# Layer with local-plus-global attention and a capacity-limited top-two mixture of experts

A Trainium2 kernel in raw Bass, and a series of changes to it. Each change is traced through the code, then its result is given.

The kernel runs three stages, each built from blocks of engine programs ordered by semaphores. Stage 1 loops over batches: it normalises rows, routes each token to two experts, scatters the rows into `xg_dram` by indirect DMA, and runs the shared feed-forward. Stage 2 loops over experts in pairs with double-buffered rows, weights and outputs; scalar fills `eo[i]`, and gpsimd stores it to `eo_dram` on `eo_stored[i]`. Stage 3 loops over batches and head groups for attention, while gpsimd gathers expert rows from `eo_dram` and vector joins both results with the residual held in `x_fin`. Sync stores `o_fin` for each batch and then loads the next `x_fin`.

## The inputs

The reference program's inputs, by name, type and shape:

~~~text
L0_attn_x: float32 [8, 512, 128]
L0_attn_norm_w: float32 [128]
L0_attn_w_q: float32 [128, 1024]
L0_attn_w_k: float32 [128, 1024]
L0_attn_w_v: float32 [128, 1024]
L0_attn_w_out: float32 [1024, 128]
L0_attn_scorer_w: float32 [128, 1]
L0_attn_scorer_b: float32 [1]
L0_ffn_router_w: float32 [8, 128]
L0_ffn_rg: float32 [8, 128, 512]
L0_ffn_ru: float32 [8, 128, 512]
L0_ffn_rd: float32 [8, 512, 128]
L0_ffn_sg: float32 [128, 1024]
L0_ffn_su: float32 [128, 1024]
L0_ffn_sd: float32 [1024, 128]
~~~

## The kernel

This version passes the check below. Parts that the changes do not touch are left out, as marked.

~~~python
import concourse.bass as bass
from concourse import mybir
from contextlib import ExitStack
def recurrent_layer(nc, x, norm_w, w_q, w_k, w_v, w_out, scorer_w, scorer_b, router_wT,
                    rg, ru, rd, sg, su, sd, out):
    F32, BF16, U32 = mybir.dt.float32, mybir.dt.bfloat16, mybir.dt.uint32
    ALU, ACT, AX = mybir.AluOpType, mybir.ActivationFunctionType, mybir.AxisListType
    B, S, D = x.shape
    P = 128
    W = S // P
    T = B * S
    H, HD = w_q.shape[1] // 64, 64
    HG = 4
    G = H // HG
    NG = 32
    KEYS = P + NG
    E, _, FR = rg.shape
    FS = sg.shape[1]
    RB, SB = FR // P, FS // P
    CAP = max(int(1.25 * T / E), 1)
    CT = CAP // P
    HALF = CAP // 2
    SLOTS = E * CAP
    HOME = (0, 2, 1, 3)
    NEG = -1e30
    BIG = 3e38
    EPS_LN, EPS_ATT, EPS_FFN = 1e-5, 1e-6, 1.1920929e-07
    DMA = 16
    ctx = ExitStack()
    def sb(name, shape, dt=F32):
        return ctx.enter_context(nc.sbuf_tensor(name, shape, dt))
    def sem(name):
        return ctx.enter_context(nc.semaphore(name))
    def wait(eng, s, value):
        if not isinstance(value, int) or value > 0:
            eng.wait_ge(s, value)
    def settle(eng):
        eng.nop(nofuse=True)
    class Chain:
# ... lines 40 to 43 left out
        def link(self, instruction):
            self.n += 1
            instruction.then_inc(self.s, 1)
            self.eng.wait_ge(self.s, self.base + self.n)
        def done(self):
            assert self.n == self.per, (self.n, self.per)
    x_rows = x.rearrange("b (w p) d -> b p w d", p=P)
    out_rows = out.rearrange("b (w p) d -> b p w d", p=P)
    with ctx:
        xg_dram = nc.dram_tensor("xg_dram", [SLOTS + 2 * W * P, D], F32, kind="Internal").ap()
        eo_dram = nc.dram_tensor("eo_dram", [SLOTS + 2 * W * P, D], F32, kind="Internal").ap()
        vg_dram = nc.dram_tensor("vg_dram", [B * NG, H * HD], F32, kind="Internal").ap()
# ... lines 56 to 62 left out
        pow_m = sb("pow_m", [P, 2 * W])
        zeros = sb("zeros", [P, D])
        onesr = sb("onesr", [B, S])
        bias_s = sb("bias_s", [P, 1])
# ... lines 67 to 71 left out
        wq = sb("wq", [D, H * HD])
        wk = sb("wk", [D, H * HD])
        wv = sb("wv", [D, H * HD])
        wo = sb("wo", [P, G, 2, D])
        dest_all = sb("dest_all", [P, B, 2, W], U32)
        valid_all = sb("valid_all", [P, B, 2, W])
        dlog_all = sb("dlog_all", [P, B, W])
        score_all = sb("score_all", [P, B, W])
        r1_all = sb("r1_all", [P, B, W])
        maskb = sb("maskb", [P, W, KEYS])
        bank = [ctx.enter_context(nc.psum_tensor(f"bank{i}", [P, 512], F32)) for i in range(8)]
        wge = [sb(f"wge{i}", [D, FR]) for i in range(2)]
        wue = [sb(f"wue{i}", [D, FR]) for i in range(2)]
        wde = [sb(f"wde{i}", [P, RB, D]) for i in range(2)]
        we_loaded = sem("we_loaded")
        wattn_loaded = sem("wattn_loaded")
        wout_loaded = sem("wout_loaded")
        eo_zeroed = sem("eo_zeroed")
        scattered = sem("scattered")
        consts = sem("consts")
        def load_expert(sp, e, i):
            sp.dma_start(wge[i][:], rg[e]).then_inc(we_loaded, DMA)
            sp.dma_start(wue[i][:], ru[e]).then_inc(we_loaded, DMA)
            sp.dma_start(wde[i][:], rd[e].rearrange("(j p) d -> p j d", p=P)).then_inc(we_loaded, DMA)
        def stage1(s1):
            def sb(name, shape, dt=F32):
                return s1.enter_context(nc.sbuf_tensor(name, shape, dt))
            def sem(name):
                return s1.enter_context(nc.semaphore(name))
            x_st = sb("x_st", [P, W, D])
            xn_st = sb("xn_st", [P, W, D])
            h_st = sb("h_st", [P, W, D])
            xn_sc = sb("xn_sc", [P, W, D])
            xnT = sb("xnT", [D, S])
            wsg = sb("wsg", [D, FS])
# ... lines 107 to 145 left out
            dn_done, ffn_saved = sem("dn_done"), sem("ffn_saved")
            lnc, rtc, pc = sem("lnc"), sem("rtc"), sem("pc")
            block = s1.enter_context(nc.Block())
            @block.sync
            def _(sp):
                sp.dma_start(x_st[:], x_rows[0]).then_inc(x_loaded, DMA)
                sp.dma_start(rs9[:, 0:E], router_wT).then_inc(small_loaded, DMA)
                sp.dma_start(rs9[:, E:E + 1], scorer_w).then_inc(small_loaded, DMA)
                sp.dma_start(normw[:], norm_w.rearrange("(d a) -> d a", a=1)).then_inc(small_loaded, DMA)
                sp.dma_start(bias_s[:], scorer_b.rearrange("(a b) -> a b", a=1).to_broadcast([P, 1]))\
                    .then_inc(small_loaded, DMA)
                sp.dma_start(wsg[:], sg).then_inc(wffn_loaded, DMA)
                sp.dma_start(wsu[:], su).then_inc(wffn_loaded, DMA)
                sp.dma_start(wsd[:], sd.rearrange("(j p) d -> p j d", p=P)).then_inc(wffn_loaded, DMA)
                sp.wait_ge(consts, 1)
                sp.dma_start(xg_dram[0:SLOTS, :].rearrange("(t p) d -> p t d", p=P),
                             zeros[:].unsqueeze(1).to_broadcast([P, SLOTS // P, D])).then_inc(xg_zeroed, DMA)
                sp.dma_start(eo_dram[SLOTS:SLOTS + 2 * W * P, :].rearrange("(t p) d -> p t d", p=P),
                             zeros[:].unsqueeze(1).to_broadcast([P, 2 * W, D])).then_inc(eo_zeroed, DMA)
                with sp.Fori(1, B) as b:
                    sp.wait_ge(xn_ready, b * 1)
                    sp.dma_start(x_st[:], x_rows[b]).then_inc(x_loaded, DMA)
                load_expert(sp, 0, 0)
                load_expert(sp, 1, 1)
                for w_sb, w_dram in ((wq, w_q), (wk, w_k), (wv, w_v)):
                    sp.dma_start(w_sb[:], w_dram).then_inc(wattn_loaded, DMA)
                for c in range(HG):
                    for f in range(2):
                        src = w_out.rearrange("(g j f q) d -> j f q g d", j=HG, f=2, q=32)[HOME[c], f]
                        sp.dma_start(wo[32 * c:32 * c + 32, :, f, :], src).then_inc(wout_loaded, DMA)
            @block.gpsimd
            def _(pool):
                n = [0]
                def link(i):
                    n[0] += 1
                    i.then_inc(pc, 1)
                    pool.wait_ge(pc, n[0])
                link(pool.memset(zeros[:], 0.0))
                pool.memset(pow_m[:], -0.5).then_inc(consts, 1)
                link(pool.affine_select(out=ident[:], in_=zeros[:], compare_op=ALU.not_equal, fill=1.0,
                                        base=0, pattern=[[-1, P]], channel_multiplier=1))
                link(pool.memset(ones_bf[:], 1.0))
                link(pool.affine_select(out=before[:], in_=ones_bf[:], compare_op=ALU.is_gt, fill=0.0,
                                        base=0, pattern=[[1, P]], channel_multiplier=-1))
                link(pool.iota(iota_e[:], pattern=[[1, E]], base=0, channel_multiplier=0,
                               allow_small_or_imprecise_dtypes=True))
                link(pool.iota(iota_g[:], pattern=[[1, NG]], base=1, channel_multiplier=0,
                               allow_small_or_imprecise_dtypes=True))
                link(pool.iota(trash[:], pattern=[[W * P, 2], [P, W]], base=SLOTS, channel_multiplier=1,
                               allow_small_or_imprecise_dtypes=True))
                link(pool.memset(own[:], 1.0))
                link(pool.affine_select(out=own[:], in_=own[:], compare_op=ALU.is_ge, fill=0.0,
                                        base=0, pattern=[[-32, HG], [0, 32]], channel_multiplier=1))
                link(pool.affine_select(out=own[:], in_=own[:], compare_op=ALU.is_ge, fill=0.0,
                                        base=31, pattern=[[32, HG], [0, 32]], channel_multiplier=-1))
                link(pool.memset(onesr[:], 1.0))
                link(pool.memset(maskb[:], 0.0))
# ... lines 203 to 205 left out
                def norm_help(b):
                    pool.wait_ge(var_ready, b * 2 + 1)
                    pool.tensor_tensor(yv[:, 0, :], var[:, 0, :], pow_m[:, 0:W], ALU.pow).then_inc(pow_ready, 1)
                    pool.wait_ge(var_ready, b * 2 + 2)
                    pool.tensor_tensor(yv[:].rearrange("p a w -> p (a w)"), var[:].rearrange("p a w -> p (a w)"),
                                       pow_m[:], ALU.pow).then_inc(pow_ready, 1)
                    pool.wait_ge(xn_ready, b * 1 + 1)
                    wait(pool, th_done, b * 1)
                    pool.tensor_tensor(h_st[:], xn_st[:], r12[:, 0, :].unsqueeze(2).to_broadcast([P, W, D]),
                                       ALU.mult).then_inc(h_ready, 1)
                    pool.tensor_copy(r1_all[:, b, :], r12[:, 0, :])
                    pool.tensor_copy(xn_all[:, b, :, :], xn_st[:]).then_inc(xn_saved, 1)
                def scatter(b):
                    wait(pool, scattered, b * (2 * W * DMA))
                    pool.wait_ge(xn_saved, b * 1 + 1)
                    pool.tensor_copy(xn_sc[:], xn_all[:, b, :, :]).then_inc(xsc_ready, 1)
                    pool.wait_ge(dest_ready, b * 1 + 1)
                    pool.tensor_copy(dest_all[:, b, :, :], dest_st[:]).then_inc(dest_saved, 1)
                    pool.wait_ge(xsc_ready, b * 1 + 1)
                    settle(pool)
                    for w in range(W):
                        for k in range(2):
                            pool.indirect_dma_start(
                                out=xg_dram, out_offset=bass.IndirectOffsetOnAxis(ap=dest_st[:, k, w:w + 1], axis=0),
                                in_=xn_sc[:, w, :], in_offset=None).then_inc(scattered, DMA)
                def body(b, last=False):
                    if not last:
                        norm_help(b + 1)
                    scatter(b)
                norm_help(0)
                pool.wait_ge(xg_zeroed, DMA)
                body(0)
                with pool.Fori(1, B - 1) as b:
                    body(b)
                body(B - 1, last=True)
            @block.vector
            def _(dve):
                ln = Chain(dve, lnc, 13)
                rt = Chain(dve, rtc, 11)
                def root(v, y, t):
                    ln.link(dve.tensor_tensor(t, y, y, ALU.mult))
                    ln.link(dve.tensor_tensor(t, t, v, ALU.mult))
                    ln.link(dve.tensor_scalar(t, t, -0.5, 1.5, ALU.mult, ALU.add))
                def ln_a(b):
                    ln.round(b)
                    dve.wait_ge(x_loaded, b * DMA + DMA)
                    for w in range(W):
                        i = dve.bn_stats(st6[:, w, :], x_st[:, w, :])
                    ln.link(i)
                    settle(dve)
                    for w in range(W):
                        i = dve.bn_aggr(mv[:, w, :], st6[:, w, :])
                    ln.link(i)
                    dve.tensor_scalar(var[:, 0, :], mv[:, :, 1], EPS_LN, None, ALU.add).then_inc(var_ready, 1)
                def ln_b(b):
                    dve.wait_ge(pow_ready, b * 2 + 1)
                    dve.wait_ge(var_ready, b * 2 + 1)
                    root(var[:, 0, :], yv[:, 0, :], t1[:, 0, :])
                    ln.link(dve.tensor_tensor(rstd[:], yv[:, 0, :], t1[:, 0, :], ALU.mult))
                    ln.link(dve.tensor_tensor(t1[:, 1, :], rstd[:], rstd[:], ALU.mult))
                    ln.link(dve.tensor_tensor(t1[:, 1, :], t1[:, 1, :], mv[:, :, 1], ALU.mult))
                    ln.link(dve.tensor_scalar(var[:, 0, :], t1[:, 1, :], EPS_ATT, None, ALU.add))
                    dve.tensor_scalar(var[:, 1, :], t1[:, 1, :], EPS_FFN, None, ALU.add).then_inc(var_ready, 1)
                def ln_c(b):
                    dve.wait_ge(pow_ready, b * 2 + 2)
                    dve.wait_ge(var_ready, b * 2 + 2)
                    root(var[:], yv[:], t1[:])
# ... lines 273 to 281 left out
                def route_a(b):
                    rt.round(b)
                    dve.wait_ge(lg_done, b * 1 + 1)
                    dve.tensor_tensor(lgs[:], lgv[:, :, 0:E], r12[:, 1, :].unsqueeze(2).to_broadcast([P, W, E]),
                                      ALU.mult)
                    rt.link(dve.tensor_tensor(sct[:], lgv[:, :, E], r12[:, 0, :], ALU.mult))
# ... lines 288 to 290 left out
                    rt.link(i)
                    settle(dve)
                    for w in range(W):
                        i = dve.max_index(ix8[:, w, :], mx8[:, w, :], lgs[:, w, :])
# ... lines 295 to 297 left out
                    for k in range(2):
                        i = dve.tensor_tensor(oh[:, k, :, :], iota_e[:].unsqueeze(1).to_broadcast([P, W, E]),
                                              ixf[:, k, :].unsqueeze(2).to_broadcast([P, W, E]), ALU.is_equal)
                    rt.link(i)
                    dve.tensor_tensor(msk[:], oh[:, 0, :, :], oh[:, 1, :, :], ALU.add).then_inc(mask_ready, 1)
                def route_b(b):
                    dve.wait_ge(pref_done, b * 1 + 1)
                    dve.tensor_tensor(pos[:], pref, carry[:].unsqueeze(1).to_broadcast([P, W, E]), ALU.add)
                    rt.link(dve.tensor_reduce(tsum[:], tot.rearrange("p w e -> p e w"), AX.X, ALU.add))
                    dve.tensor_tensor(carry[:], carry[:], tsum[:], ALU.add).then_inc(pref_read, 1)
# ... lines 308 to 345 left out
                body(0)
                with dve.Fori(1, B - 1) as b:
                    body(b)
                body(B - 1, last=True)
            @block.scalar
            def _(act):
                def save_shared(b):
                    act.wait_ge(dn_done, b * SB + SB)
                    act.activation(ffn_all[:, b, :, :].rearrange("p w d -> p (w d)"), down[:], ACT.Copy)\
                        .then_inc(ffn_saved, 1)
                def body(b, first=False):
                    act.wait_ge(tx_done, b * 1 + 1)
                    wait(act, gu_done, b * SB)
                    act.activation(xnT[:], tx[0][:], ACT.Copy).then_inc(xnT_ready, 1)
                    if not first:
                        save_shared(b - 1)
                    for j in range(SB):
                        n = b * SB + j
                        act.wait_ge(gu_done, n + 1)
                        wait(act, act_ready, n - 1)
                        act.activation(sil[:, j % 2, :], gate[j % 2][:], ACT.Silu).then_inc(silu_done, 1)
                body(0, first=True)
                with act.Fori(1, B) as b:
                    body(b)
                save_shared(B - 1)
            @block.tensor
            def _(pe):
# ... lines 373 to 419 left out
                body(0, first=True)
                with pe.Fori(1, B) as b:
                    body(b)
                down_part(B - 1, SB - 1)
        def stage2(s2):
            def sb(name, shape, dt=F32):
                return s2.enter_context(nc.sbuf_tensor(name, shape, dt))
            def sem(name):
                return s2.enter_context(nc.semaphore(name))
            xgr = [sb(f"xgr{i}", [P, CT, D]) for i in range(2)]
            xgT = [sb(f"xgT{i}", [D, CAP]) for i in range(2)]
            acte = [sb(f"acte{i}", [P, RB, CAP]) for i in range(2)]
            sile = sb("sile", [P, 2, HALF])
            eo = [sb(f"eo{i}", [P, CT, D]) for i in range(2)]
            gate, up, tb, dn = bank[0:2], bank[2:4], bank[4:6], bank[6:8]
            STEPS = 2 * RB
            xgr_loaded = [sem(f"xgr_loaded{i}") for i in range(2)]
            w2_loaded = [sem(f"w2_loaded{i}") for i in range(2)]
            eo_stored = [sem(f"eo_stored{i}") for i in range(2)]
            xt_done, xgT_ready, egu_done, esilu_done = sem("xt_done"), sem("xgT_ready"), sem("egu_done"), sem("esilu_done")
            eact_ready, edn_done, eo_saved = sem("eact_ready"), sem("edn_done"), sem("eo_saved")
            block = s2.enter_context(nc.Block())
            @block.sync
            def _(sp):
                def rows(e, i):
                    sp.dma_start(xgr[i][:], xg_dram[bass.ds(e * CAP, CAP), :].rearrange("(s p) d -> p s d", p=P))\
                        .then_inc(xgr_loaded[i], DMA)
                sp.wait_ge(scattered, B * 2 * W * DMA)
                rows(0, 0)
                rows(1, 1)
                with sp.Fori(1, E // 2) as r:
                    for i in range(2):
                        e = r * 2 + i
                        sp.wait_ge(xt_done, e - 1)
                        rows(e, i)
                        sp.wait_ge(edn_done, e - 1)
                        sp.dma_start(wge[i][:], rg[bass.ds(e, 1)].rearrange("a d f -> d (a f)")).then_inc(w2_loaded[i], DMA)
                        sp.dma_start(wue[i][:], ru[bass.ds(e, 1)].rearrange("a d f -> d (a f)")).then_inc(w2_loaded[i], DMA)
                        sp.dma_start(wde[i][:], rd[bass.ds(e, 1)].rearrange("a (j p) d -> p (a j) d", p=P))\
                            .then_inc(w2_loaded[i], DMA)
            @block.gpsimd
            def _(pool):
                with pool.Fori(0, E // 2) as r:
                    for i in range(2):
                        e = r * 2 + i
                        pool.wait_ge(eo_saved, e + 1)
                        pool.dma_start(eo_dram[bass.ds(e * CAP, CAP), :].rearrange("(s p) d -> p s d", p=P), eo[i][:])\
                            .then_inc(eo_stored[i], DMA)
                for i in range(2):
                    pool.wait_ge(eo_stored[i], E // 2 * DMA)
            @block.scalar
            def _(act):
                def save(e, i, r):
                    act.wait_ge(edn_done, e + 1)
                    wait(act, eo_stored[i], r * DMA)
                    act.activation(eo[i][:, 0:4, :].rearrange("p s d -> p (s d)"), dn[0][:], ACT.Copy)
                    act.activation(eo[i][:, 4, :], dn[1][:, 0:D], ACT.Copy).then_inc(eo_saved, 1)
                def body(r, first=False):
                    for i in range(2):
                        e = r * 2 + i
                        for s in range(STEPS):
                            n = e * STEPS + s
                            act.wait_ge(egu_done, n + 1)
                            wait(act, eact_ready, n - 1)
                            act.activation(sile[:, s % 2, :], gate[s % 2][:, 0:HALF], ACT.Silu).then_inc(esilu_done, 1)
                            if s == 1 and not (first and i == 0):
                                save(e - 1, 1 - i, r - 1 + i)
                body(0, first=True)
                with act.Fori(1, E // 2) as r:
                    body(r)
                save(E - 1, 1, E // 2 - 1)
            @block.vector
            def _(dve):
                def turned(e, i):
                    dve.wait_ge(xt_done, e + 1)
                    dve.tensor_copy(xgT[i][:, 0:512], tb[0][:])
                    dve.tensor_copy(xgT[i][:, 512:CAP], tb[1][:, 0:CAP - 512]).then_inc(xgT_ready, 1)
                def body(r, last=False):
                    for i in range(2):
                        e = r * 2 + i
                        for s in range(STEPS):
                            n = e * STEPS + s
                            j, h = s // 2, s % 2
                            dve.wait_ge(esilu_done, n + 1)
                            if s == 0:
                                wait(dve, edn_done, e - 1)
                            dve.tensor_tensor(acte[i][:, j, h * HALF:(h + 1) * HALF], sile[:, h, :], up[h][:, 0:HALF],
                                              ALU.mult).then_inc(eact_ready, 1)
                            if s == 0 and not (last and i == 1):
                                turned(e + 1, 1 - i)
                turned(0, 0)
                body(0)
                with dve.Fori(1, E // 2 - 1) as r:
                    body(r)
                body(E // 2 - 1, last=True)
            @block.tensor
            def _(pe):
# ... lines 517 to 554 left out
                body(0, first=True)
                with pe.Fori(1, E // 2 - 1) as r:
                    body(r)
                body(E // 2 - 1, last=True)
                down(E - 1, 1)
        def choose(s3, kg_all, vg_all, gm_all, wts):
            with ExitStack() as own_mem:
                def sb(name, shape, dt=F32):
                    return own_mem.enter_context(nc.sbuf_tensor(name, shape, dt))
                def sem(name):
                    return s3.enter_context(nc.semaphore(name))
# ... lines 566 to 584 left out
                def _(pe):
                    for w in range(W):
                        i = pe.transpose(bank[0][0:B, w * P:(w + 1) * P], score_all[:, :, w], ident[:])
                    i.then_inc(sc_done, 1)
                    pe.wait_ge(sel_ready, 1)
                    for a in range(2):
                        for w in range(W):
                            o = (a * W + w) * B
                            i = pe.transpose(bank[1][:, o:o + B], sel8[:, a, w * P:(w + 1) * P], ident[0:B, 0:B])
                    i.then_inc(selc_done, 1)
                    pe.wait_ge(seln_ready, 1)
                    for f in range(2):
                        for c in range(4):
                            for w in range(W):
                                i = pe.matmul(bank[2][32 * c:32 * c + 32, f * D:(f + 1) * D],
                                              seln[:, 4 * f + c, w, :], xn_all[:, 4 * f + c, w, :],
                                              start=(w == 0), stop=(w == W - 1))
                    i.then_inc(hgr_done, 1)
                    pe.wait_ge(hgr_ready, 1)
                    for f in range(2):
                        i = pe.transpose(bank[3][:, f * P:(f + 1) * P], hgr[:, f, :], ident[:])
                    i.then_inc(hgT_done, 1)
                    pe.wait_ge(hgT_ready, 1)
                    pe.wait_ge(wattn_loaded, 3 * DMA)
                    for f in range(2):
                        for n in range(2):
                            i = pe.matmul(bank[4 + 2 * f + n][:], hgT[:, f * P:(f + 1) * P], wv[:, n * 512:(n + 1) * 512],
                                          start=True, stop=True)
                    i.then_inc(vg_done, 1)
                    for m in range(2 * G):
                        i = pe.matmul(bank[m // 2][:, (m % 2) * B * NG:(m % 2 + 1) * B * NG], wk[:, m * P:(m + 1) * P],
                                      hgT[:], start=True, stop=True)
                    i.then_inc(kg_done, 1)
                @block.scalar
                def _(act):
                    act.activation(e2[:], dlog_all[:], ACT.Exp).then_inc(e2_ready, 1)
                    act.wait_ge(vg_done, 1)
                    for m in range(4):
                        i = act.activation(vgs[:, m // 2, (m % 2) * 512:(m % 2 + 1) * 512], bank[4 + m][:], ACT.Copy)
                    i.then_inc(vgs_ready, 1)
                @block.sync
                def _(sp):
                    sp.wait_ge(vgs_ready, 1)
                    sp.dma_start(vg_dram.rearrange("(f p) e -> p f e", p=P), vgs[:]).then_inc(vg_stored, DMA)
                    sp.wait_ge(vg_stored, DMA)
                    for c in range(HG):
                        src = vg_dram.rearrange("(b s) (g j d) -> j s b g d", s=NG, j=HG, d=HD)[HOME[c]]
                        for b in range(B):
                            sp.dma_start(vg_all[32 * c:32 * c + 32, b, :, :], src[:, b]).then_inc(vg_loaded, DMA)
                    sp.wait_ge(vg_loaded, HG * B * DMA)
                @block.vector
                def _(dve):
# ... lines 637 to 649 left out
                    ch.link(dve.tensor_copy(selc[:].rearrange("p a w b -> p (a w b)"), bank[1][:, 0:2 * W * B]))
                    cum = selc[:, 1, :, :].rearrange("p w b -> p b w").unsqueeze(3).to_broadcast([P, B, W, NG])
                    place = iota_g[:].unsqueeze(1).unsqueeze(1).to_broadcast([P, B, W, NG])
                    dve.tensor_tensor(selr[:], selc[:, 0, :, :].rearrange("p w b -> p b w"), r1_all[:], ALU.mult)
                    ch.link(dve.tensor_tensor(eqg[:], place, cum, ALU.is_equal))
                    dve.tensor_tensor(seln[:], eqg[:], selr[:].unsqueeze(3).to_broadcast([P, B, W, NG]), ALU.mult)\
                        .then_inc(seln_ready, 1)
                    ch.link(dve.tensor_tensor(gm_all[:], place, cum, ALU.is_gt))
# ... lines 658 to 673 left out
        def stage3(s3):
            def sb(name, shape, dt=F32):
                return s3.enter_context(nc.sbuf_tensor(name, shape, dt))
            def sem(name):
                return s3.enter_context(nc.semaphore(name))
# ... lines 679 to 706 left out
            USES = 6
            TURNS = W + 1
            a_done, a_evac, hts_ready, kg_ready, vgbd_ready = (sem(n) for n in
                ("a_done", "a_evac", "hts_ready", "kg_ready", "vgbd_ready"))
            sx_done, sy_done, sx_read, sy_read = (sem(n) for n in ("sx_done", "sy_done", "sx_read", "sy_read"))
            exp_done, rec_ready, prob_ready = (sem(n) for n in ("exp_done", "rec_ready", "prob_ready"))
            turn_done, turn_evac, pv_done, o_evac = (sem(n) for n in ("turn_done", "turn_evac", "pv_done", "o_evac"))
            out_done, out_read, mask_set = sem("out_done"), sem("out_read"), sem("mask_set")
            gd_ready, gathered, gw_ready = sem("gd_ready"), sem("gathered"), sem("gw_ready")
            ff_ready, ef_ready, fin_ready, out_stored = sem("ff_ready"), sem("ef_ready"), sem("fin_ready"), sem("out_stored")
            xf_loaded, fc = sem("xf_loaded"), sem("fc")
            block = s3.enter_context(nc.Block())
            @block.sync
            def _(sp):
                def finish(b):
                    sp.wait_ge(fin_ready, b * 1 + 1)
                    sp.dma_start(out_rows[b], o_fin[:]).then_inc(out_stored, DMA)
                sp.dma_start(x_fin[:], x_rows[0]).then_inc(xf_loaded, DMA)
                with sp.Fori(0, B - 1) as b:
                    finish(b)
                    sp.dma_start(x_fin[:], x_rows[b + 1]).then_inc(xf_loaded, DMA)
                finish(B - 1)
                sp.wait_ge(out_stored, B * DMA)
            @block.tensor
            def _(pe):
                def project(b, g):
                    i, par = b * G + g, g % 2
                    if g == 0:
                        pe.wait_ge(hts_ready, b * 1 + 1)
                    for m in range(USES):
                        wait(pe, a_evac, i * USES + m - 1)
                        o = pa[m % 2]
                        if m < 4:
                            w_sb, blk = (wq, wk)[m // 2], 2 * g + m % 2
                            t = pe.matmul(o[:], w_sb[:, blk * P:(blk + 1) * P], hTs[:], start=True, stop=True)
                        else:
                            for w in range(2):
                                u = 2 * (m - 4) + w
# ... lines 745 to 792 left out
                def output(b):
                    pe.wait_ge(o_evac, b * (2 * G) + 2 * G)
                    for o, s_read, w0 in ((sx, sx_read, 0), (sy, sy_read, 2)):
# ... lines 796 to 801 left out
                        t.then_inc(out_done, 1)
                def step(b, g, first=False, last=False):
                    scores(b, g)
                    if not (first and g == 0):
                        values(b if g else b - 1, (g - 1) % G)
                    if not (last and g == G - 1):
                        project(b if g < G - 1 else b + 1, (g + 1) % G)
                    turn(b, g)
                    if g == 0 and not first:
                        output(b - 1)
                project(0, 0)
                for g in range(G):
                    step(0, g, first=True)
                pe.wait_ge(wout_loaded, 2 * HG * DMA)
                with pe.Fori(1, B - 1) as b:
                    for g in range(G):
                        step(b, g)
                for g in range(G):
                    step(B - 1, g, last=True)
                values(B - 1, G - 1)
                output(B - 1)
            @block.vector
            def _(dve):
                fin = Chain(dve, fc, 4)
                def mask_scores(b, g, w):
                    n = (b * G + g) * W + w
                    wait(dve, exp_done, n - 1)
                    for o, c0, s_done, s_read in ((sx, 0, sx_done, sx_read), (sy, 2, sy_done, sy_read)):
                        dve.wait_ge(s_done, n + 1)
                        settle(dve)
                        for c in range(2):
                            t = dve.tensor_tensor_reduce(out=sm[w % 2][:, c0 + c, :], in0=o[:, c * KEYS:(c + 1) * KEYS],
# ... lines 834 to 854 left out
                def join(b):
                    fin.round(b)
                    dve.wait_ge(gw_ready, b * 1 + 1)
                    fin.link(dve.tensor_tensor(ff[:], g_st[:, 0, :, :], g_st[:, 1, :, :], ALU.add))
                    dve.tensor_tensor(ff[:], ff[:], ffn_all[:, b, :, :], ALU.add).then_inc(ff_ready, 1)
                    for o, w0, n in ((sx, 0, 1), (sy, 2, 2)):
                        dve.wait_ge(out_done, b * 2 + n)
                        dve.tensor_tensor(ss[:, w0:w0 + 2, :], o[:, 0:2 * D].rearrange("p (w d) -> p w d", w=2),
                                          xn_all[:, b, w0:w0 + 2, :], ALU.add).then_inc(out_read, 1)
                def close(b):
                    dve.wait_ge(ef_ready, b * 1 + 1)
                    fin.link(dve.tensor_scalar(ef[:], ef[:], 1.0, None, ALU.add))
                    dve.wait_ge(out_read, b * 2 + 2)
                    dve.tensor_tensor(ss[:], ss[:], ff[:], ALU.mult)
                    fin.link(dve.reciprocal(ef[:], ef[:]))
                    fin.link(dve.tensor_tensor(ss[:], ss[:], ef[:], ALU.mult))
                    dve.wait_ge(xf_loaded, b * DMA + DMA)
                    wait(dve, out_stored, b * DMA)
                    dve.tensor_tensor(o_fin[:], ss[:], x_fin[:], ALU.add).then_inc(fin_ready, 1)
                    fin.done()
                def step(b, g, first=False, last=False):
                    if g == 0:
                        wait(dve, mask_set, b * 1)
                    mask_scores(b, g, 0)
                    mask_scores(b, g, 1)
                    invert(b, g, 0)
                    mask_scores(b, g, 2)
                    invert(b, g, 1)
                    mask_scores(b, g, 3)
                    if g == G - 1 and not last:
                        dve.wait_ge(sy_read, (b * G + g) * W + W)
                        dve.tensor_copy(maskb[:, :, P:KEYS], gm_all[:, b + 1, :, :]).then_inc(mask_set, 1)
                    invert(b, g, 2)
                    invert(b, g, 3)
                    if not (last and g == G - 1):
                        take(b if g < G - 1 else b + 1, (g + 1) % G)
                    if not first:
                        if g == 0:
                            join(b - 1)
                        if g == 1:
                            close(b - 1)
                take(0, 0)
                for g in range(G):
                    step(0, g, first=True)
                with dve.Fori(1, B - 1) as b:
                    for g in range(G):
                        step(b, g)
                for g in range(G):
                    step(B - 1, g, last=True)
                join(B - 1)
                close(B - 1)
            @block.scalar
            def _(act):
                def exps(b, g, w):
                    i = b * G + g
                    n = i * W + w
                    act.wait_ge(sy_read, n + 1)
                    wait(act, rec_ready, n - 1)
                    wait(act, prob_ready, n - 1)
                    for c in range(HG):
                        t = act.activation(ex[w % 2][:, c, :], sm[w % 2][:, c, :], ACT.Exp, bias=nmx[w % 2][:, c:c + 1],
                                           scale=-1.0, accum_out=ssum[w % 2][:, c:c + 1])
                    t.then_inc(exp_done, 1)
                def save_values(b, g):
                    for f in range(2):
                        act.wait_ge(pv_done, (b * G + g) * 2 + f + 1)
                        act.activation(oT[:, g, f, :], ob[f][:], ACT.Copy).then_inc(o_evac, 1)
                def save_turned(b, g):
                    for u in range(TURNS):
                        act.wait_ge(turn_done, (b * G + g) * TURNS + u + 1)
                        o = tb[(g + u) % 2]
                        dst = pT[:, u, :, :].rearrange("p c q -> p (c q)") if u < W else pTg[:]
                        act.activation(dst, o[:], ACT.Copy).then_inc(turn_evac, 1)
                def sigmoid_part(b):
                    act.wait_ge(ff_ready, b * 1 + 1)
                    act.activation(ef[:], ff[:], ACT.Exp, scale=-1.0).then_inc(ef_ready, 1)
                def step(b, g, first=False):
                    for w in range(W):
                        exps(b, g, w)
                    if not (first and g == 0):
                        save_values(b if g else b - 1, (g - 1) % G)
                    save_turned(b, g)
                    if g == 0 and not first:
                        sigmoid_part(b - 1)
                for g in range(G):
                    step(0, g, first=True)
                with act.Fori(1, B) as b:
                    for g in range(G):
                        step(b, g)
                save_values(B - 1, G - 1)
                sigmoid_part(B - 1)
            @block.gpsimd
            def _(pool):
# ... lines 948 to 950 left out
                def global_keys(b, g):
                    i, par = b * G + g, g % 2
                    wait(pool, sy_done, (i - 1) * W)
                    pool.tensor_copy(kT[par][:, :, :, P:KEYS],
                                     kg_all[:, 2 * g:2 * g + 2, b, :].unsqueeze(2).to_broadcast([P, 2, W, NG]))\
                        .then_inc(kg_ready, 1)
                def global_values(b, g):
                    i, par = b * G + g, g % 2
                    wait(pool, pv_done, (i - 1) * 2)
                    v = vg_all[:, b, g, :].rearrange("p (f d) -> p f d", f=2)
                    pool.tensor_tensor(vgbd[par][:], v.unsqueeze(2).to_broadcast([P, 2, HG, 32]),
                                       own[:].unsqueeze(1).to_broadcast([P, 2, HG, 32]), ALU.mult).then_inc(vgbd_ready, 1)
                def divide(b, g, w):
                    n = (b * G + g) * W + w
# ... lines 965 to 967 left out
                    for dst, k0, k1 in ((prob, 0, P), (probg, P, KEYS)):
                        t = pool.tensor_tensor(dst[:, w, :, :], ex[w % 2][:, :, k0:k1],
                                               rec[w % 2][:].unsqueeze(2).to_broadcast([P, HG, k1 - k0]), ALU.mult)
                    t.then_inc(prob_ready, 1)
                picks = [(k, w) for w in range(W) for k in range(2)]
                def gather(b, some):
                    for k, w in some:
                        pool.indirect_dma_start(out=g_st[:, k, w, :], out_offset=None, in_=eo_dram,
                                                in_offset=bass.IndirectOffsetOnAxis(ap=gd[:, k, w:w + 1], axis=0))\
                            .then_inc(gathered, DMA)
                def step(b, g, last=False):
                    if g == G - 1 and not last:
                        own_rows(b + 1)
                    if not (last and g == G - 1):
                        ahead = (b if g < G - 1 else b + 1, (g + 1) % G)
                        global_keys(*ahead)
                    for w in range(W):
                        divide(b, g, w)
                    if not (last and g == G - 1):
                        global_values(*ahead)
                    if g == 1:
                        wait(pool, ff_ready, b * 1)
                        pool.tensor_copy(gd[:], dest_all[:, b, :, :]).then_inc(gd_ready, 1)
                        pool.wait_ge(gd_ready, b * 1 + 1)
                        settle(pool)
                    if g >= 1:
                        gather(b, picks[3 * (g - 1):3 * g])
                    if g == G - 1:
                        pool.wait_ge(gathered, (b + 1) * (2 * W * DMA))
                        pool.tensor_tensor(g_st[:].rearrange("p k w d -> p (k w) d"),
                                           g_st[:].rearrange("p k w d -> p (k w) d"),
                                           wts[:, b, :, :].rearrange("p k w -> p (k w)").unsqueeze(2)
                                           .to_broadcast([P, 2 * W, D]), ALU.mult).then_inc(gw_ready, 1)
                own_rows(0)
                global_keys(0, 0)
                global_values(0, 0)
                pool.wait_ge(eo_zeroed, DMA)
                with pool.Fori(0, B - 1) as b:
                    for g in range(G):
                        step(b, g)
                for g in range(G):
                    step(B - 1, g, last=True)
        for stage in (stage1, stage2, stage3):
            with ExitStack() as s:
                stage(s)
def kernel(**inputs):
    import numpy as _np
    import concourse.bacc as _bacc
    from concourse import mybir as _mybir
    from concourse.bass_utils import run_bass_kernel_spmd as _run
    nc = _bacc.Bacc("TRN2", target_bir_lowering=False, num_devices=1)
    arrays, args = {}, []
    for name in ["L0_attn_x", "L0_attn_norm_w", "L0_attn_w_q", "L0_attn_w_k", "L0_attn_w_v", "L0_attn_w_out",
                 "L0_attn_scorer_w", "L0_attn_scorer_b", "L0_ffn_router_w", "L0_ffn_rg", "L0_ffn_ru", "L0_ffn_rd",
                 "L0_ffn_sg", "L0_ffn_su", "L0_ffn_sd"]:
# ... lines 1023 to 1025 left out
        args.append(nc.dram_tensor("in_" + name, a.shape, _mybir.dt.from_np(a.dtype), kind="ExternalInput").ap())
    shape = inputs["L0_attn_x"].shape
    out = nc.dram_tensor("out_0", shape, _mybir.dt.float32, kind="ExternalOutput").ap()
# ... lines 1029 to 1032 left out
~~~

## The check

Each version is built for the chip and then run in the instruction-level simulator with its race detector on. The run must end, and the outputs must be finite and agree with the reference within bounds. A version can fail by a data race (a PSUM bank conflict among them), a semaphore race, a deadlock, NaN or inf, wrong values, a read of memory that it has not written, or a refusal by the build. The simulator fills memory that was never written with NaN and refuses most reads of bytes that still belong to an earlier tile.

## Change 1, to the kernel above

~~~diff
--- before.py
+++ after.py
@@ -86,7 +86,7 @@
         we_loaded = sem("we_loaded")
         wattn_loaded = sem("wattn_loaded")
         wout_loaded = sem("wout_loaded")
-        eo_zeroed = sem("eo_zeroed")
+        eo_stored = [sem(f"eo_stored{i}") for i in range(2)]
         scattered = sem("scattered")
         consts = sem("consts")
         def load_expert(sp, e, i):
@@ -160,8 +160,6 @@
                 sp.wait_ge(consts, 1)
                 sp.dma_start(xg_dram[0:SLOTS, :].rearrange("(t p) d -> p t d", p=P),
                              zeros[:].unsqueeze(1).to_broadcast([P, SLOTS // P, D])).then_inc(xg_zeroed, DMA)
-                sp.dma_start(eo_dram[SLOTS:SLOTS + 2 * W * P, :].rearrange("(t p) d -> p t d", p=P),
-                             zeros[:].unsqueeze(1).to_broadcast([P, 2 * W, D])).then_inc(eo_zeroed, DMA)
                 with sp.Fori(1, B) as b:
                     sp.wait_ge(xn_ready, b * 1)
                     sp.dma_start(x_st[:], x_rows[b]).then_inc(x_loaded, DMA)
@@ -182,6 +180,10 @@
                     pool.wait_ge(pc, n[0])
                 link(pool.memset(zeros[:], 0.0))
                 pool.memset(pow_m[:], -0.5).then_inc(consts, 1)
+                for k in range(2):
+                    pool.dma_start(eo_dram[SLOTS + k * W * P:SLOTS + (k + 1) * W * P, :]
+                                   .rearrange("(t p) d -> p t d", p=P),
+                                   zeros[:].unsqueeze(1).to_broadcast([P, W, D])).then_inc(eo_stored[k], DMA)
                 link(pool.affine_select(out=ident[:], in_=zeros[:], compare_op=ALU.not_equal, fill=1.0,
                                         base=0, pattern=[[-1, P]], channel_multiplier=1))
                 link(pool.memset(ones_bf[:], 1.0))
@@ -435,7 +437,6 @@
             STEPS = 2 * RB
             xgr_loaded = [sem(f"xgr_loaded{i}") for i in range(2)]
             w2_loaded = [sem(f"w2_loaded{i}") for i in range(2)]
-            eo_stored = [sem(f"eo_stored{i}") for i in range(2)]
             xt_done, xgT_ready, egu_done, esilu_done = sem("xt_done"), sem("xgT_ready"), sem("egu_done"), sem("esilu_done")
             eact_ready, edn_done, eo_saved = sem("eact_ready"), sem("edn_done"), sem("eo_saved")
             block = s2.enter_context(nc.Block())
@@ -466,12 +467,12 @@
                         pool.dma_start(eo_dram[bass.ds(e * CAP, CAP), :].rearrange("(s p) d -> p s d", p=P), eo[i][:])\
                             .then_inc(eo_stored[i], DMA)
                 for i in range(2):
-                    pool.wait_ge(eo_stored[i], E // 2 * DMA)
+                    pool.wait_ge(eo_stored[i], (E // 2 + 1) * DMA)
             @block.scalar
             def _(act):
                 def save(e, i, r):
                     act.wait_ge(edn_done, e + 1)
-                    wait(act, eo_stored[i], r * DMA)
+                    act.wait_ge(eo_stored[i], r * DMA + DMA)
                     act.activation(eo[i][:, 0:4, :].rearrange("p s d -> p (s d)"), dn[0][:], ACT.Copy)
                     act.activation(eo[i][:, 4, :], dn[1][:, 0:D], ACT.Copy).then_inc(eo_saved, 1)
                 def body(r, first=False):
@@ -724,6 +725,7 @@
                 sp.dma_start(x_fin[:], x_rows[0]).then_inc(xf_loaded, DMA)
                 with sp.Fori(0, B - 1) as b:
                     finish(b)
+                    sp.wait_ge(out_stored, b * DMA + DMA)
                     sp.dma_start(x_fin[:], x_rows[b + 1]).then_inc(xf_loaded, DMA)
                 finish(B - 1)
                 sp.wait_ge(out_stored, B * DMA)
@@ -869,7 +871,6 @@
                     fin.link(dve.reciprocal(ef[:], ef[:]))
                     fin.link(dve.tensor_tensor(ss[:], ss[:], ef[:], ALU.mult))
                     dve.wait_ge(xf_loaded, b * DMA + DMA)
-                    wait(dve, out_stored, b * DMA)
                     dve.tensor_tensor(o_fin[:], ss[:], x_fin[:], ALU.add).then_inc(fin_ready, 1)
                     fin.done()
                 def step(b, g, first=False, last=False):
@@ -1001,8 +1002,9 @@
                 own_rows(0)
                 global_keys(0, 0)
                 global_values(0, 0)
-                pool.wait_ge(eo_zeroed, DMA)
-                with pool.Fori(0, B - 1) as b:
+                for g in range(G):
+                    step(0, g)
+                with pool.Fori(1, B - 1) as b:
                     for g in range(G):
                         step(b, g)
                 for g in range(G):
~~~

The change zeroes the trash rows of `eo_dram` from the gpsimd queue on `eo_stored`, shifts that semaphore's counts, moves the `out_stored` wait from `close` to sync, and peels gpsimd's first batch. Two things are to be checked: whether every `eo_stored[i]` wait matches the zeroing plus stores issued by then, and whether `close` overwrites `o_fin` only after its previous store has finished.

`link(pool.memset(zeros[:], 0.0))` waits for the memset before the two zeroing DMAs. DMA `k` adds 16 to `eo_stored[k]`, which is now an outer semaphore and keeps its count into stage 2. `save(e, i, r)` is called with `e = 2r + i`, so `r` stores of `eo[i]` precede it, and zeroing plus stores give `r * DMA + DMA`, the awaited value. The next store of `eo[i]` waits for `eo_saved` from this save, so no later DMA can fill that count. After `E // 2` stores per buffer the total is `(E // 2 + 1) * DMA`, which pool awaits before it reaches any `gather`.

In stage 3 sync issues store `b` of `o_fin`, waits for `out_stored` at `b * DMA + DMA`, and only then loads `x_fin` for `b + 1`. `close(b + 1)` needs `xf_loaded` at `(b + 2) * 16`, which includes that load. Its write of `o_fin` therefore follows the end of store `b`. The peeled batch 0, `Fori(1, B - 1)` and batch B - 1 cover each batch once.

Verdict: it passes the check.

Result: the version passed the check.

## Change 2, to the kernel above

~~~diff
--- before.py
+++ after.py
@@ -466,7 +466,7 @@
                         pool.dma_start(eo_dram[bass.ds(e * CAP, CAP), :].rearrange("(s p) d -> p s d", p=P), eo[i][:])\
                             .then_inc(eo_stored[i], DMA)
                 for i in range(2):
-                    pool.wait_ge(eo_stored[i], E // 2 * DMA)
+                    pool.wait_ge(eo_stored[i], (E // 2 + 1) * DMA)
             @block.scalar
             def _(act):
                 def save(e, i, r):
~~~

The change raises the wait on each `eo_stored[i]` that ends stage 2's gpsimd program from `E // 2` to `E // 2 + 1` DMA increments. Two things are to be checked: whether the DMAs that increment `eo_stored[i]` add up to `(E // 2 + 1) * DMA`, and whether all expert rows of `eo_dram` have landed before stage 3's `gather` reads them.

`eo_stored[i]` is created in stage 2 and starts at zero. Its increments come from the store in gpsimd's loop, `.then_inc(eo_stored[i], DMA)`, which runs `E // 2` times for each `i`. Those stores all go out: store `e` waits for `eo_saved` at `e + 1`, `save` is called once per expert, and its own wait of `r * DMA` asks only for stores of earlier experts. Each semaphore therefore ends at `E // 2 * 16`, with the loop behind it.

The closing wait asks for `(E // 2 + 1) * 16`, which is 16 more, or one whole DMA. Any further store would have to come from gpsimd itself, and gpsimd is parked at `i = 0` on `eo_stored[0]`.

The expert rows have all landed at `E // 2 * DMA`, and `gather` stands after the wait on the same engine, so no row can be read early. But gpsimd never leaves stage 2, so no `gather` is issued, `gw_ready` stays at zero and `join` could never pass. The kernel cannot end.

Verdict: it deadlocks.

Result: the version deadlocked.

~~~text
DeadlockException: Deadlock detected!
simulate(): machine quiescent with 5 timeline(s) still parked — deadlock:
  The program has branches, so an instruction said to be still to come may never run.
  Core 0: PL is stuck at I-1169 (EventSemaphore, just after kernel.py:466): eo_stored0 (Sem139) is 64 and must be >= 80. Everything found on this core that adds to it has run; PL I-1155 (DMACopy, kernel.py:466) is the last in program order.
  Core 0: ACT is stuck at I-1957 (EventSemaphore, just before kernel.py:620): barrier_Pool_Activation_PE_DVE_SP_release (Sem97) is 0 and must be >= 1. PL I-1966 (EventSemaphore) would add 4, but comes 4 instructions after I-1169, where PL is stuck; 2 more instructions would add to it.
[cut]
~~~

## Change 3, to the kernel above

~~~diff
--- before.py
+++ after.py
@@ -1001,8 +1001,9 @@
                 own_rows(0)
                 global_keys(0, 0)
                 global_values(0, 0)
-                pool.wait_ge(eo_zeroed, DMA)
-                with pool.Fori(0, B - 1) as b:
+                for g in range(G):
+                    step(0, g)
+                with pool.Fori(1, B - 1) as b:
                     for g in range(G):
                         step(b, g)
                 for g in range(G):
~~~

The change removes stage 3's gpsimd wait on `eo_zeroed` and unrolls that engine's batch 0 ahead of a loop that now starts at 1. Two things are to be checked: whether the peeled `step(0, g)` calls and the shorter loop cover each batch once with correct wait values, and whether the zeroing of `eo_dram`'s trash rows is ordered before `gather` reads them.

The peeled loop runs `step(0, g)` for every `g`, `Fori(1, B - 1)` runs batches 1 to B - 2, and the last loop runs B - 1, so each batch occurs once. With `b` the integer 0, `wait` skips `ff_ready` at 0 and the zero values of `(i - 1) * W` and `(i - 1) * 2` at `i = 1`; a wait for zero passes at once anyway. Batch 0 issues `2 * W` gathers and waits for `2 * W * DMA`.

Sync issues the trash-row zeroing before the `Fori(1, B)` loads of `x_st`. Both have 128 partitions as slowest dimension, so both use all 16 DMA engines. The Trainium skill, "DMA: Bandwidth & Descriptors", states that an engine's semaphore increment lands only after every earlier write from that engine.

`ln_a(1)` waits for `x_loaded` at 32, and load 2, held behind `xn_ready` at 2, cannot fill that count, so load 1 has posted on all 16 engines and the zeroing has landed. Pool's `norm_help(1)` waits for `var_ready` at 3, which needs `ln_a(1)`, and every `gather` comes later on pool.

Verdict: it passes the check.

Result: the version passed the check.

## Change 4, to the kernel above

~~~diff
--- before.py
+++ after.py
@@ -222,7 +222,6 @@
                     pool.wait_ge(dest_ready, b * 1 + 1)
                     pool.tensor_copy(dest_all[:, b, :, :], dest_st[:]).then_inc(dest_saved, 1)
                     pool.wait_ge(xsc_ready, b * 1 + 1)
-                    settle(pool)
                     for w in range(W):
                         for k in range(2):
                             pool.indirect_dma_start(
@@ -252,7 +251,6 @@
                     for w in range(W):
                         i = dve.bn_stats(st6[:, w, :], x_st[:, w, :])
                     ln.link(i)
-                    settle(dve)
                     for w in range(W):
                         i = dve.bn_aggr(mv[:, w, :], st6[:, w, :])
                     ln.link(i)
~~~

The change removes the `settle` nop before the indirect DMAs in `scatter` and the one between the `bn_stats` and `bn_aggr` loops in `ln_a`. Two things are to be checked: whether every `indirect_dma_start` is ordered after the writes of `xn_sc` and `dest_st`, and whether every `bn_aggr` is ordered after the `bn_stats` write of the `st6` slice it reads.

In `scatter`, `pool.tensor_copy(xn_sc[:], ...)` increments `xsc_ready`, and `pool.wait_ge(xsc_ready, b * 1 + 1)` still stands directly before the DMA loops. The increment is attached to the copy, so it fires when the copy completes. For `dest_st`, `pool.wait_ge(dest_ready, b * 1 + 1)` stands earlier on the same queue and already guards pool's own read into `dest_all`. DMA waits are taken on the issuing sequencer before dispatch, so all `2 * W` indirect DMAs come after both. The removed `eng.nop(nofuse=True)` carries no increment and no wait of its own.

In `ln_a`, the loop leaves `i` as the last `bn_stats`. `ln.link(i)` attaches an increment to it, then executes `self.eng.wait_ge(self.s, self.base + self.n)`. The wait therefore covers slice `W - 1` directly. Slices 0 to `W - 2` were written by earlier instructions of VectorE's strict FIFO, with at least one further `bn_stats` and the wait between each write and its reader. Every `bn_aggr` stands behind that wait and reads a finished `st6` slice.

Verdict: it passes the check.

Result: the version passed the check.

## Change 5, to the kernel above

~~~diff
--- before.py
+++ after.py
@@ -471,7 +471,7 @@
             def _(act):
                 def save(e, i, r):
                     act.wait_ge(edn_done, e + 1)
-                    wait(act, eo_stored[i], r * DMA)
+                    act.wait_ge(eo_stored[i], r * DMA + DMA)
                     act.activation(eo[i][:, 0:4, :].rearrange("p s d -> p (s d)"), dn[0][:], ACT.Copy)
                     act.activation(eo[i][:, 4, :], dn[1][:, 0:D], ACT.Copy).then_inc(eo_saved, 1)
                 def body(r, first=False):
~~~

The change makes stage 2's `save` wait for `eo_stored[i]` to reach `r * DMA + DMA` instead of `r * DMA`, unconditionally. Two things are to be checked: whether `eo[i]` is rewritten only after its previous store has finished reading it, and whether `eo_stored[i]` can reach the awaited value without a store that itself waits for this `save` to increment `eo_saved`.

`save(e, i, r)` is called with `e = 2r + i`, so exactly `r` earlier stores read `eo[i]`, and together they add `r * DMA` to `eo_stored[i]`. A wait for that value already orders the rewrite after the previous store. The new value is higher, so `eo[i]` can never be overwritten too early.

The extra 16 must come from store `r` of `eo[i]`, which is the store of expert `e` itself. Scalar's first call is in `body(0, first=True)` at `i = 1`, `s == 1`: `save(0, 0, 0)`, which waits for `eo_stored[0]` at 16. Stage 2 creates that semaphore at zero, and its first increment is gpsimd's store of expert 0. That store stands behind `pool.wait_ge(eo_saved, e + 1)`, here 1. `eo_saved` is incremented by the second activation of this same `save`, after the wait.

Scalar waits for gpsimd and gpsimd waits for scalar. Scalar has issued `STEPS + 2` SiLU activations, so vector's wait for `esilu_done` at `STEPS + 3` is never met either, and stage 2 stops.

Verdict: it deadlocks.

Result: the version deadlocked.

~~~text
DeadlockException: Deadlock detected!
simulate(): machine quiescent with 45 timeline(s) still parked — deadlock:
  core 0 I-1202: parked on SemWait { wait: SyncWait { sync_type: semaphore, id: 139, ant_name: Some("eo_stored0"), wait_mode: sem_ge_imm, wait_value: Some(16), wait_reg: None }, receive_overhead_ns: 8 }
  core 0 I-1203: parked on DeviceAcquire { device: Engine { engine: Activation, component: WAIT_STAGE }, role: OTHER, parts: DeviceParts { mask: 65535, mode: 0 } }
  core 0 I-1205: parked on DeviceAcquire { device: Engine { engine: Activation, component: WAIT_STAGE }, role: OTHER, parts: DeviceParts { mask: 65535, mode: 0 } }
  core 0 I-1375: parked on SemWait { wait: SyncWait { sync_type: semaphore, id: 144, ant_name: Some("esilu_done"), wait_mode: sem_ge_imm, wait_value: Some(11), wait_reg: None }, receive_overhead_ns: 7 }
[cut]
~~~

## Change 6, on top of change 1

~~~diff
--- before.py
+++ after.py
@@ -725,7 +725,6 @@
                 sp.dma_start(x_fin[:], x_rows[0]).then_inc(xf_loaded, DMA)
                 with sp.Fori(0, B - 1) as b:
                     finish(b)
-                    sp.wait_ge(out_stored, b * DMA + DMA)
                     sp.dma_start(x_fin[:], x_rows[b + 1]).then_inc(xf_loaded, DMA)
                 finish(B - 1)
                 sp.wait_ge(out_stored, B * DMA)
~~~

The change removes sync's wait on `out_stored` between `finish(b)` and the next load of `x_fin` in stage 3. Two things are to be checked: whether the store that reads `o_fin` has completed before the next `close` writes `o_fin`, and whether `close` has finished reading `x_fin` before the next load overwrites it.

In the version it starts from, `close` has no wait on `out_stored`, so `xf_loaded` is the only wait on a sync DMA before its write of `o_fin`. Sync now issues store `b` and then load `b + 1` back to back on its own queue. Both move [P, W, D] with 128 partitions outermost, so each is split over all 16 engines and, on each ring, the store's descriptors precede the load's.

The Trainium skill, "DMA: Bandwidth & Descriptors", states that within one queue of one engine a completed later descriptor guarantees that an earlier one has finished reading, though not writing. `close(b + 1)` waits for `xf_loaded` at `(b + 2) * 16`. Loads 0 to `b + 1` supply exactly that, and load `b + 2` stands behind `finish(b + 1)`, which needs this `close`, so all 16 engines have finished load `b + 1` and store `b` has finished reading `o_fin`. Of store `b`'s accesses, only that read conflicts with the new write.

For `x_fin`, the reader is the `tensor_tensor` in `close(b)`, which increments `fin_ready` on completion. `finish(b)` waits for `fin_ready` at `b + 1` before either DMA, so load `b + 1` follows that read.

Verdict: it passes the check.

Result: the version passed the check.

## Change 7, to the kernel above

~~~diff
--- before.py
+++ after.py
@@ -869,7 +869,6 @@
                     fin.link(dve.reciprocal(ef[:], ef[:]))
                     fin.link(dve.tensor_tensor(ss[:], ss[:], ef[:], ALU.mult))
                     dve.wait_ge(xf_loaded, b * DMA + DMA)
-                    wait(dve, out_stored, b * DMA)
                     dve.tensor_tensor(o_fin[:], ss[:], x_fin[:], ALU.add).then_inc(fin_ready, 1)
                     fin.done()
                 def step(b, g, first=False, last=False):
~~~

The change removes the vector engine's wait on `out_stored` in `close`, leaving the `xf_loaded` wait directly before the write of `o_fin`. Two things are to be checked: whether the remaining waits order the write of `o_fin` after the previous batch's store has read it, and whether `fin_ready` still orders each store in `finish` after the write of the `o_fin` it sends.

Sync runs `finish(b)`, which stores `o_fin`, and next issues the load of `x_fin` for `b + 1` on the same queue. Vector's `close(b + 1)` still waits for `xf_loaded` at `(b + 1) * DMA + DMA`, the sum of loads 0 to `b + 1`. Load `b + 2` cannot contribute, because it follows `finish(b + 1)`, which needs this `close`.

Store and load both have 128 partitions as slowest dimension, so each has a share on all 16 rings, the store's ahead of the load's. By the Trainium skill, "DMA: Bandwidth & Descriptors", when a later descriptor of one ring completes, the earlier ones have finished reading. The full `xf_loaded` count therefore shows that store `b` has read all of `o_fin`, which is all that the overwrite needs of that store.

In the other direction, the `tensor_tensor` that writes `o_fin` carries `.then_inc(fin_ready, 1)`, once per batch, fired on completion. `finish(b)` waits for `b * 1 + 1` before its `dma_start`. Each store sends its own batch, and the closing wait for `out_stored` at `B * DMA` still collects all B stores.

Verdict: it passes the check.

Result: the version passed the check.
